# Finer parts for the softmax weights in the two GAT node tails: six parts instead of three, alternating weight buffers, and a shorter lag of node groups behind the tail quads

A Trainium2 kernel in raw Bass, reviewed for correctness before it was run.

## The reference

~~~python
import numpy as np
import jax
import jax.numpy as jnp
def _softmax(x, axis=-1):
    return jax.nn.softmax(x, axis=axis)
def _gelu(x):
    return jax.nn.gelu(x, approximate=True)
def _silu(x):
    return jax.nn.silu(x)
def _sigmoid(x):
    return jax.nn.sigmoid(x)
def _layernorm(x, axis=-1, eps=1e-05):
    m = jnp.mean(x, axis=axis, keepdims=True)
    v = jnp.var(x, axis=axis, keepdims=True)
    return (x - m) / jnp.sqrt(v + eps)
def _scatter_add(tgt, idx, src, axis=0):
    return tgt.at[idx].add(src)
def _segment_sum(src, seg, n):
    return jax.ops.segment_sum(src, seg, n)
kernel_name = 'mk_gnn_resnorm_d2_gnn_r8_cada85'
def setup_inputs(seed: int=0):
    np.random.seed(seed)
    _w = jnp.asarray
    def _rec_inputs():
        import jax
        import jax.numpy as jnp
        _gk = jax.random.key(seed)
        x = -0.0003713 + 1 * jax.random.normal(jax.random.fold_in(_gk, 1), (12500, 128), jnp.float32)
        _s = jax.random.randint(jax.random.fold_in(_gk, 2), (100000,), 0, 12500, jnp.int32)
        _d = jax.random.randint(jax.random.fold_in(_gk, 3), (100000,), 0, 12500, jnp.int32)
        _loop = jnp.arange(12500, dtype=jnp.int32)
        src = jnp.concatenate([_s, _d, _loop])
        dst = jnp.concatenate([_d, _s, _loop])
        _o = jnp.argsort(dst, stable=True)
        src = src[_o]
        dst = dst[_o]
        edge_weight = jax.random.uniform(jax.random.fold_in(_gk, 13), (212500,), jnp.float32, 0.0, 1)
        return (x, src, dst, edge_weight)
    x, src, dst, edge_weight = _rec_inputs()
    def _L0_gnn_setup():
        import jax, jax.numpy as jnp
        import numpy as np
        N_NODES = 12500
        N_EDGES = 75000
        HIDDEN = 128
        HEADS = 4
        HEAD_DIM = HIDDEN // HEADS
        NEG_SLOPE = 0.2
        def gat_conv(x, edge_index, W, att_src, att_dst, bias):
            N = x.shape[0]
            loops = jnp.arange(N, dtype=edge_index.dtype)
            src = jnp.concatenate([edge_index[0], loops])
            dst = jnp.concatenate([edge_index[1], loops])
            h = (x @ W).reshape(N, HEADS, HEAD_DIM)
            a_src = jnp.einsum('nhc,hc->nh', h, att_src)
            a_dst = jnp.einsum('nhc,hc->nh', h, att_dst)
            e = a_src[src] + a_dst[dst]
            e = jnp.where(e > 0, e, NEG_SLOPE * e)
            e_max = jax.ops.segment_max(e, dst, num_segments=N)
            e_max = jnp.where(jnp.isfinite(e_max), e_max, 0.0)
            ex = jnp.exp(e - e_max[dst])
            denom = jax.ops.segment_sum(ex, dst, num_segments=N)
            alpha = ex / (denom[dst] + 1e-16)
            msg = h[src] * alpha[:, :, None]
            out = jax.ops.segment_sum(msg, dst, num_segments=N)
            return out.reshape(N, HIDDEN) + bias
        key = jax.random.key(seed)
        ks = jax.random.split(key, 12)
        s_in = 1.0 / np.sqrt(HIDDEN)
        s_att = 1.0 / np.sqrt(HEAD_DIM)
        inp = {'x': jax.random.normal(ks[0], (N_NODES, HIDDEN), dtype=jnp.float32), 'edge_index': jax.random.randint(ks[1], (2, N_EDGES), 0, N_NODES, dtype=jnp.int64), 'W1': jax.random.normal(ks[2], (HIDDEN, HIDDEN), dtype=jnp.float32) * s_in, 'att_src1': jax.random.normal(ks[3], (HEADS, HEAD_DIM), dtype=jnp.float32) * s_att, 'att_dst1': jax.random.normal(ks[4], (HEADS, HEAD_DIM), dtype=jnp.float32) * s_att, 'bias1': jnp.zeros((HIDDEN,), dtype=jnp.float32), 'W2': jax.random.normal(ks[5], (HIDDEN, HIDDEN), dtype=jnp.float32) * s_in, 'att_src2': jax.random.normal(ks[6], (HEADS, HEAD_DIM), dtype=jnp.float32) * s_att, 'att_dst2': jax.random.normal(ks[7], (HEADS, HEAD_DIM), dtype=jnp.float32) * s_att, 'bias2': jnp.zeros((HIDDEN,), dtype=jnp.float32)}
        return inp
    _L0_gnn_all = _L0_gnn_setup()
    _L0_gnn_in = {k: v for k, v in _L0_gnn_all.items() if k in ('W1', 'att_src1', 'att_dst1', 'bias1', 'W2', 'att_src2', 'att_dst2', 'bias2')}
    del _L0_gnn_all
    def _L1_gnn_setup():
        import jax, jax.numpy as jnp
        import numpy as np
        N_NODES = 6250
        N_EDGES = 100000
        HID = 128
        key = jax.random.key(seed)
        ks = jax.random.split(key, 10)
        s_msg = 1.0 / np.sqrt(2 * HID + 1)
        s_u1 = 1.0 / np.sqrt(2 * HID)
        s_u2 = 1.0 / np.sqrt(HID)
        return {'z': jax.random.normal(ks[0], (N_NODES, HID), dtype=jnp.float32), 'edge_weight': jax.random.uniform(ks[1], (N_EDGES,), dtype=jnp.float32), 'edge_src': jax.random.randint(ks[2], (N_EDGES,), 0, N_NODES), 'edge_dst': jax.random.randint(ks[3], (N_EDGES,), 0, N_NODES), 'Wm': jax.random.normal(ks[4], (2 * HID + 1, HID), dtype=jnp.float32) * s_msg, 'bm': jax.random.normal(ks[5], (HID,), dtype=jnp.float32) * s_msg, 'W1': jax.random.normal(ks[6], (2 * HID, HID), dtype=jnp.float32) * s_u1, 'b1': jax.random.normal(ks[7], (HID,), dtype=jnp.float32) * s_u1, 'W2': jax.random.normal(ks[8], (HID, HID), dtype=jnp.float32) * s_u2, 'b2': jax.random.normal(ks[9], (HID,), dtype=jnp.float32) * s_u2}
    _L1_gnn_all = _L1_gnn_setup()
    _L1_gnn_in = {k: v for k, v in _L1_gnn_all.items() if k in ('Wm', 'bm', 'W1', 'b1', 'W2', 'b2')}
    del _L1_gnn_all
    return {'x': x, 'src': src, 'dst': dst, 'edge_weight': edge_weight, 'L0_gnn_W1': _L0_gnn_in['W1'], 'L0_gnn_att_src1': _L0_gnn_in['att_src1'], 'L0_gnn_att_dst1': _L0_gnn_in['att_dst1'], 'L0_gnn_bias1': _L0_gnn_in['bias1'], 'L0_gnn_W2': _L0_gnn_in['W2'], 'L0_gnn_att_src2': _L0_gnn_in['att_src2'], 'L0_gnn_att_dst2': _L0_gnn_in['att_dst2'], 'L0_gnn_bias2': _L0_gnn_in['bias2'], 'L1_gnn_Wm': _L1_gnn_in['Wm'], 'L1_gnn_bm': _L1_gnn_in['bm'], 'L1_gnn_W1': _L1_gnn_in['W1'], 'L1_gnn_b1': _L1_gnn_in['b1'], 'L1_gnn_W2': _L1_gnn_in['W2'], 'L1_gnn_b2': _L1_gnn_in['b2']}
def reference(x, src, dst, edge_weight, L0_gnn_W1, L0_gnn_att_src1, L0_gnn_att_dst1, L0_gnn_bias1, L0_gnn_W2, L0_gnn_att_src2, L0_gnn_att_dst2, L0_gnn_bias2, L1_gnn_Wm, L1_gnn_bm, L1_gnn_W1, L1_gnn_b1, L1_gnn_W2, L1_gnn_b2):
    import jax
    import jax.numpy as jnp
    def _L0_gnn_ref(x, edge_index, W1, att_src1, att_dst1, bias1, W2, att_src2, att_dst2, bias2):
        import jax, jax.numpy as jnp
        import numpy as np
        N_NODES = 12500
        N_EDGES = 75000
        HIDDEN = 128
        HEADS = 4
        HEAD_DIM = HIDDEN // HEADS
        NEG_SLOPE = 0.2
        def gat_conv(x, edge_index, W, att_src, att_dst, bias):
            N = x.shape[0]
            loops = jnp.arange(N, dtype=edge_index.dtype)
            src = jnp.concatenate([edge_index[0], loops])
            dst = jnp.concatenate([edge_index[1], loops])
            h = (x @ W).reshape(N, HEADS, HEAD_DIM)
            a_src = jnp.einsum('nhc,hc->nh', h, att_src)
            a_dst = jnp.einsum('nhc,hc->nh', h, att_dst)
            e = a_src[src] + a_dst[dst]
            e = jnp.where(e > 0, e, NEG_SLOPE * e)
            e_max = jax.ops.segment_max(e, dst, num_segments=N)
            e_max = jnp.where(jnp.isfinite(e_max), e_max, 0.0)
            ex = jnp.exp(e - e_max[dst])
            denom = jax.ops.segment_sum(ex, dst, num_segments=N)
            alpha = ex / (denom[dst] + 1e-16)
            msg = h[src] * alpha[:, :, None]
            out = jax.ops.segment_sum(msg, dst, num_segments=N)
            return out.reshape(N, HIDDEN) + bias
        x = jax.nn.relu(gat_conv(x, edge_index, W1, att_src1, att_dst1, bias1))
        x = jax.nn.relu(gat_conv(x, edge_index, W2, att_src2, att_dst2, bias2))
        return x
    def _L1_gnn_ref(z, edge_weight, edge_src, edge_dst, Wm, bm, W1, b1, W2, b2):
        import jax, jax.numpy as jnp
        import numpy as np
        N_NODES = 6250
        N_EDGES = 100000
        HID = 128
        n, H = z.shape
        Wd, Ws, ww = (Wm[:H], Wm[H:2 * H], Wm[2 * H])
        msgs = z[edge_dst] @ Wd + z[edge_src] @ Ws + edge_weight[:, None] * ww[None, :] + bm
        agg = jax.ops.segment_max(msgs, edge_dst, num_segments=n)
        deg = jax.ops.segment_sum(jnp.ones_like(edge_weight), edge_dst, num_segments=n)
        agg = jnp.where(deg[:, None] > 0, agg, jnp.zeros((), dtype=z.dtype))
        W1a, W1b = (W1[:H], W1[H:])
        hidden = jax.nn.relu(z @ W1a + agg @ W1b + b1)
        return hidden @ W2 + b2
    edge_index = jnp.stack([src, dst])
    x = _layernorm(x + _L0_gnn_ref(x, edge_index, L0_gnn_W1, L0_gnn_att_src1, L0_gnn_att_dst1, L0_gnn_bias1, L0_gnn_W2, L0_gnn_att_src2, L0_gnn_att_dst2, L0_gnn_bias2), axis=-1)
    x = _layernorm(x + _L1_gnn_ref(x, edge_weight, src, dst, L1_gnn_Wm, L1_gnn_bm, L1_gnn_W1, L1_gnn_b1, L1_gnn_W2, L1_gnn_b2), axis=-1)
    return x
_drawn_inputs = setup_inputs
def setup_inputs(seed=0):
    import zlib
    import numpy as np
    out = dict(_drawn_inputs(seed))
    spreads = {'L0_gnn_bias1': (0.0, 0.1), 'L0_gnn_bias2': (0.0, 0.1)}
    factors = {'edge_weight': 8.0,
     'L0_gnn_att_dst1': 6.88,
     'L0_gnn_att_src2': 8.0,
     'L0_gnn_att_dst2': 26.262}
    for name, (base, spread) in spreads.items():
        noise = np.random.default_rng([zlib.crc32(name.encode()), seed]).standard_normal(out[name].shape)
        drawn = base * np.exp(spread * noise) if base else spread * noise
        out[name] = jnp.asarray(drawn.astype(out[name].dtype))
    for name, factor in factors.items():
        out[name] = (out[name] * factor).astype(out[name].dtype)
    return out
~~~

## The kernel before

This version passed the check below.

Parts that the change does not touch are left out, as marked.

~~~python
import itertools
from contextlib import ExitStack
import concourse.bass as bass
from concourse import mybir
F32 = mybir.dt.float32
I32 = mybir.dt.int32
ALU = mybir.AluOpType
ACT = mybir.ActivationFunctionType
AX_X = mybir.AxisListType.X
ENG = mybir.EngineType
P = 128
HID = 128
HEADS = 4
HD = HID // HEADS
N_NODES = 12500
N_EDGES = 212500
NT = -(-N_NODES // P)
N_PAD = NT * P
LAST_ROWS = N_NODES - (NT - 1) * P
CB = 32
NB = 52
NCH = NB * CB
KB = NCH // P
E_PAD = NCH * P
SC = 4
NS = CB // SC
RING = 5
HW = HD + 1
TW = HEADS * HW
RW = TW + 2 * HEADS
AW = TW + HEADS
QS = 4
UQ = 9
US = UQ * QS
UP = 2 * UQ
SPARE = 24
NQ = NB * UQ + SPARE
UNITS = -(-NQ // UQ)
LAST_Q = NQ - (UNITS - 1) * UQ
NJ = 2048
JB = NJ // P
XW = P + 2
XR = 8
KQ = 32
STEPS = 7
GT = 4
NG = -(-NT // GT)
NH = NT // 2
PARTS = [(0, 32), (32, 64), (64, NT)]
PT = 34
BIG = 1.0e30
SLOPE = 0.2
EPS = 1.0e-5
assert KB * P == NCH and KB <= KQ and HEADS * CB == P and NH * 2 == NT
assert UNITS == NB + 3 and LAST_Q == 6 and NJ >= NQ * QS and NH == NB - 3
def due(value):
    return not isinstance(value, int) or value > 0
def batches(eng, body):
    for b in range(RING):
        body(b, b, 0)
    with eng.Fori(1, NB // RING - 1) as it:
        for r in range(RING):
            body(RING * it + r, r, it)
    for b in range((NB // RING - 1) * RING, NB):
        body(b, b % RING, b // RING)
def before(r, it):
    return (r - 1, it) if r else (RING - 1, it - 1)
def quads_of(u):
    return LAST_Q if isinstance(u, int) and u == UNITS - 1 else UQ
def tiles_of(g):
    return min(GT, NT - g * GT)
def window(j):
    starts = [c + QS * (c // CB) for c in range(NCH)]
    lo = sum(f + NT - 1 <= j * P for f in starts)
    return lo, max(sum(f <= j * P + P - 1 for f in starts), lo + 1)
FIRST_COLS = {"WT": HID, "att": 2 * HEADS, "Wx": RW}
REST_COLS = {"WT": HID, "att": 2 * HEADS, "Wx": RW, "Wz": HID, "WdT": HID, "U1z": HID, "U1a": HID, "U2": HID, "cols": 8, "bias2": HID, "b2": HID}
def columns(widths, name):
    at = sum(w for n, w in itertools.takewhile(lambda e: e[0] != name, widths.items()))
    return slice(at, at + widths[name])
def gnn_program(nc, x, xt, dst_rows, dst_ends, dst_last, d_idx, d_ew, first, rest, out):
    with ExitStack() as ctx:
        def sb(name, shape, dt=F32):
            return ctx.enter_context(nc.sbuf_tensor(name, shape, dt))
        def sem(name):
            return ctx.enter_context(nc.semaphore(name))
        def sems(name, n):
            return [sem(f"{name}{i}") for i in range(n)]
        def dram(name, shape, dt=F32):
            return nc.dram_tensor(name, shape, dt).ap()
        ctx.enter_context(nc.allow_non_contiguous_dma(reason="small index and weight layouts"))
        table = [dram(f"table{l}", [N_PAD, TW]) for l in range(2)]
        ztable = dram("ztable", [N_PAD, HID])
# ... lines 94 to 102 left out
        G = sb("G", [P, RING, CB, RW])
# ... lines 104 to 111 left out
        S = sb("S", [P, RING, QS, P])
# ... lines 113 to 119 left out
        kx = sb("kx", [1, 2, HEADS])
        adst = sb("adst", [P, NT, 2 * HEADS])
        es = sb("es", [P, NT, HEADS])
        has = sb("has", [P, P])
        ident = sb("ident", [P, P])
# ... lines 125 to 142 left out
        ST = ch[:, :, :].rearrange("p (a n) f -> p a (n f)", a=2)
        node_buf = Gf[:, 2 * CB * RW:4 * CB * RW]
        def nb_part(at, n, w):
            return node_buf[:, at:at + n * GT * w].rearrange("p (n t f) -> p n t f", n=n, t=GT)
        xin = node_buf[:, 0:XR * GT * P].rearrange("p (n f) -> p n f", n=XR)
        own = nb_part(0, 3, TW)
        xg = nb_part(3 * GT * TW, 3, HID)
        O = nb_part(3 * GT * (TW + HID), 3, HID)
        XT = node_buf[:, 5120:6144].rearrange("p (n f) -> p n f", n=2)
        HT = nb_part(6144, 4, RW)
        zb_in = nb_part(0, 3, HID)
        OF = nb_part(3072, 4, HID)
        zh_in = node_buf[:, 1536:3072].rearrange("p (n f) -> p n f", n=3)
        Hs = node_buf[:, 6144:7168].rearrange("p (n f) -> p n f", n=2)
        wts = st[:, :, :, :].rearrange("p a s f -> p (a s f)")
        def wt_part(n, k):
            return wts[:, n * PT * HEADS:(n + k) * PT * HEADS].rearrange("p (k t h) -> p k t h", k=k, t=PT)
        w_m, w_x, w_e, w_d, w_a = wt_part(0, 1), wt_part(1, 2), wt_part(3, 2), wt_part(5, 1), wt_part(6, 2)
        lnb = xr[:, :, :, :].rearrange("p a s f -> p (a s f)")
        stats = lnb[:, 0:12 * GT].rearrange("p (n t f) -> p n t f", n=2, t=GT)
        mv = lnb[:, 256:256 + 4 * GT].rearrange("p (n t f) -> p n t f", n=2, t=GT)
        std, rstd, nmr = (lnb[:, at:at + 2 * GT].rearrange("p (n t) -> p n t", n=2) for at in (384, 448, 512))
        has_t = lnb[:, 640:640 + P]
        xrf = [xr[:, n, :, :].rearrange("p s f -> p (s f)") for n in range(3)]
        stf = [st[:, n, :, :].rearrange("p s f -> p (s f)") for n in range(3)]
        ebuf = xrf + [isend[:, 0:512]]
        mbuf = stf + [isend[:, 512:1024]]
        zt_in = isend[:, 1024:1280]
        has_b = isend[:, 1280:1536]
        zh_t = adf[:, 0:256]
        zh_o = adf[:, 256:512]
        def room(at, n):
            return accf[:, at:at + n]
        ends_i = room(0, 2 * NCH).bitcast(I32).rearrange("p (a c) -> p a c", a=2)
        rows_i = room(2 * NCH, KB * XW).bitcast(I32).rearrange("p (k f) -> p k f", k=KB)
# ... lines 178 to 194 left out
        def pb(name, n=512):
            return ctx.enter_context(nc.psum_tensor(name, [P, n], F32))
# ... lines 197 to 199 left out
        ET, MT = bP[:, P:2 * P], bP[:, 2 * P:3 * P]
# ... lines 201 to 217 left out
        exps, v_made, chain = sem("exps"), sem("v_made"), sem("chain")
        s_abs, s_made, sel_done, acc_step = sem("s_abs"), sem("s_made"), sem("sel_done"), sem("acc_step")
        step_in, v_turned, v_added, scanned, s_turned, r_made = (sems("step_in", 4), sem("v_turned"), sem("v_added"), sem("scanned"),
                                                                 sem("s_turned"), sem("r_made"))
# ... lines 222 to 224 left out
        stored = sems("stored", 4)
        wx_made, w_exp, al_made, own_made, o_made = sem("wx_made"), sem("w_exp"), sem("al_made"), sem("own_made"), sem("o_made")
        ln_in, ln_std, ln_made, zt_out, zb_out = sem("ln_in"), sem("ln_std"), sem("ln_made"), sems("zt_out", 2), sems("zb_out", 2)
        has_ps, has_made, has_out = sem("has_ps"), sem("has_made"), sem("has_out")
# ... lines 229 to 235 left out
        B_OF = [11, 11, 10, 10, 10]
        U_OF = [11] * RING
# ... lines 238 to 240 left out
        def unit_landed(l, r, it):
            return it + 1 + l * U_OF[r]
        def quad(l, u, i):
            return l * NQ + UQ * u + i
        def onehots(r, i):
            return (UQ * r + i) % RING
        def in_layer(l, u):
            return l < 2 and (not isinstance(u, int) or u < NB)
        def bank_of(l, u, r, k):
            return W_bank[(UP * r + k) % 5] if in_layer(l, u) else bS[k % 3]
        def acc_before(l):
            return (0, 5 * NQ, 10 * NQ)[l]
        def acc_done(l, u, i, n):
            return acc_before(l) + (5 if l < 2 else 4) * (UQ * u + i) + n
        def groups_after(q):
            return () if q < 7 or q == 22 else (q - 7,) if q < 22 else (15,)
        def part_of(g):
            return 0 if g < 8 else 1 if g < 16 else 2
        def table_rows(t, g, w=None):
            rows = t[g * GT * P:(g * GT + tiles_of(g)) * P, :]
            return rows.rearrange("(t p) f -> p t f", p=P)
        def sync_program(sp):
            def x_load(g):
                if g >= XR:
                    sp.wait_ge(y_made, 2 * (g - XR + 1))
                sp.dma_start(xin[:, g % XR], xt[g]).then_inc(xin_in[g % XR], 16)
            def table_store(phase, to, g):
                n, w = tiles_of(g), TW if phase < 2 else HID
                if phase == 1:
                    sp.wait_ge(pooled, g + 1)
                else:
                    sp.wait_ge(ht_made, phase * NH + min(2 * g + 2, NH))
                sp.dma_start(table_rows(to, g), HT[:, g % 4, 0:n, 0:w]).then_inc(stored[g % 4], 16)
            def idx_load(l, b, r, it):
# ... lines 275 to 278 left out
                sp.dma_start(idx[:, r, :], d_idx[b]).then_inc(idx_in[r], 16)
            sp.dma_start(last_i, dst_last.rearrange("(a n) -> a n", a=1).to_broadcast([P, NCH])).then_inc(in_last, 16)
            for g in range(4):
                x_load(g)
# ... lines 283 to 308 left out
            def mask_load(l, b, r, it):
# ... lines 310 to 316 left out
                sp.dma_start(goes[:, r % 3].rearrange("p a c -> p (a c)"),
                             d_goes.rearrange("b a c -> b (a c)")[bass.ds(b, 1), :].to_broadcast([P, 2 * (CB + 1)])).then_inc(mask_in[r], 16)
            def sel_load(l, u, r, it):
                free = acc_done(l, u - RING, 8, 5 if l < 2 else 4) if not isinstance(u, int) or u >= RING else acc_before(l)
                if due(free):
                    sp.wait_ge(acc_step, free)
                    sp.nop(nofuse=True)
                n = quads_of(u) * QS
# ... lines 325 to 333 left out
            def drel_load(l, u, first, last):
                for i in range(first, min(last, quads_of(u))):
# ... lines 336 to 339 left out
                    rows = d_drel.rearrange("(q s) f -> q (s f)", s=QS)[bass.ds(u * UQ + i, 1)]
                    sp.dma_start(xrf[i % 3], rows.to_broadcast([P, QS * P])).then_inc(xr_in[i % 3], 16)
            def gat_loads(l):
                if l == 0:
# ... lines 344 to 381 left out
            def own_load(phase, g):
                l, n = phase - 1, tiles_of(g)
                if g >= 3:
                    sp.wait_ge(o_made if phase == 1 else ln_in, g - 2)
                sp.dma_start(own[:, g % 3, 0:n], table_rows(table[l], g)).then_inc(own_in[g % 3], 16)
                if phase == 2:
                    if g < NG - 1:
                        sp.dma_start(xg[:, g % 3], x[g * GT * P:(g + 1) * GT * P, :].rearrange("(t p) f -> p t f", p=P)).then_inc(own_in[g % 3], 32)
                    else:
                        full = (NT - 1) * P
                        sp.dma_start(xg[:, g % 3, 0], x[full - P:full, :]).then_inc(own_in[g % 3], 16)
                        sp.dma_start(xg[0:LAST_ROWS, g % 3, 1], x[full:N_NODES, :]).then_inc(own_in[g % 3], 16)
            def z_store(g):
                n, cols = tiles_of(g), slice(g * GT * P, (g * GT + tiles_of(g)) * P)
                sp.wait_ge(xt_made, NG + g + 1)
                sp.dma_start(zt[:, cols], XT[:, g % 2, 0:n * P]).then_inc(zt_out[g % 2], 16)
                sp.dma_start(table_rows(zrow, g), acc[:, g * GT:g * GT + n, 0:HID]).then_inc(zb_out[g % 2], 16)
            def node_loads(phase):
                l = phase - 1
# ... lines 401 to 412 left out
                if phase == 2:
                    sp.wait_ge(has_made, 1)
                    sp.dma_start(has_row, has_t[0:NT, :]).then_inc(has_out, 16)
                    sp.wait_ge(has_out, 16)
                    for n in range(2):
# ... lines 418 to 420 left out
            def max_loads():
                l = 2
                def step_load(b, st_):
                    n, k = NS * b + st_, st_ % 4
                    if due(n - 3):
                        sp.wait_ge(scanned, n - 3)
                        sp.nop(nofuse=True)
                    sp.dma_start(ebuf[k], d_ew.rearrange("(s f) -> s f", f=SC * P)[bass.ds(n, 1)].to_broadcast([P, SC * P])).then_inc(step_in[k], 16)
                    rows = d_neg[bass.ds(n * SC, SC), 0:P].unsqueeze(0).to_broadcast([P, SC, P])
                    sp.dma_start(mbuf[k].rearrange("p (c f) -> p c f", c=SC), rows).then_inc(step_in[k], 16)
                def body(b, r, it):
# ... lines 432 to 437 left out
                    if not isinstance(b, int) or 1 <= b <= NH:
# ... lines 439 to 442 left out
                        hr = has_row.rearrange("(h t) p -> h (t p)", t=2)[bass.ds(b - 1, 1)]
                        sp.dma_start(has_b, hr.to_broadcast([P, 2 * P])).then_inc(zt_got, 16)
                        if due(b - 1):
                            sp.dma_start(zh[:, bass.ds((b - 2) * 2 * P, 2 * P)], zh_o).then_inc(zh_out, 16)
# ... lines 447 to 452 left out
            def final_loads():
# ... lines 454 to 457 left out
                def load(g):
                    n = tiles_of(g)
                    if g >= 3:
                        sp.wait_ge(f_h, g - 2)
                    sp.dma_start(zh_in[:, g % 3, 0:n * P], zh[:, g * GT * P:(g * GT + n) * P]).then_inc(fin_in[g % 3], 16)
                    if g >= 3:
                        sp.wait_ge(f_o, g - 2)
                    sp.dma_start(zb_in[:, g % 3, 0:n], table_rows(zrow, g)).then_inc(fin_in[g % 3], 16)
                def store(g):
                    sp.wait_ge(f_y, g + 1)
                    if g < NG - 1:
                        sp.dma_start(out[g * GT * P:(g + 1) * GT * P, :].rearrange("(t p) f -> p t f", p=P), OF[:, g % 4]).then_inc(out_stored[g % 4], 32)
                    else:
                        full = (NT - 1) * P
                        sp.dma_start(out[full - P:full, :], OF[:, g % 4, 0]).then_inc(out_stored[g % 4], 16)
                        sp.dma_start(out[full:N_NODES, :], OF[0:LAST_ROWS, g % 4, 1]).then_inc(out_stored[g % 4], 16)
# ... lines 474 to 486 left out
        def pool_program(pool):
# ... lines 488 to 498 left out
            def node_tables(g):
                n, w = tiles_of(g), g * GT
                rows = HT[:, g % 4, 0:n]
                pool.wait_ge(ht_made, NH + min(2 * g + 2, NH))
                cols = rows[:, :, 0:TW].rearrange("p t (h f) -> p t h f", h=HEADS)[:, :, :, 0:HD]
                add = bias2b.rearrange("p (h f) -> p h f", h=HEADS).unsqueeze(1).to_broadcast([P, n, HEADS, HD])
                pool.tensor_tensor(cols, cols, add, ALU.add)
                pool.tensor_copy(adst[:, w:w + n, :], rows[:, :, TW:RW]).then_inc(pooled, 1)
            def slot_rows():
                pool.wait_ge(cj_made, 1)
                for j in range(JB):
                    pool.indirect_dma_start(got_i[:, j, :], None, dst_rows,
                                            bass.IndirectOffsetOnAxis(ap=jsm[:, 1, j:j + 1].bitcast(I32), axis=0)).then_inc(grow_in, 16)
            def own_rows(phase, g):
                n, a = tiles_of(g), g * GT
                at = a - PARTS[part_of(g)][0]
                def alpha(k):
                    return w_a[:, k, at:at + n].unsqueeze(3).to_broadcast([P, n, HEADS, HD])
                mine = own[:, g % 3, 0:n].rearrange("p t (h f) -> p t h f", h=HEADS)[:, :, :, 0:HD]
                cells = acc[:, a:a + n, 0:TW].rearrange("p t (h f) -> p t h f", h=HEADS)[:, :, :, 0:HD]
                seen = (1 if phase == 1 else 3) * 16
                base = 0 if phase == 1 else 16 * (NG // 3 + (1 if g % 3 < NG % 3 else 0))
                if g == 0 or part_of(g) != part_of(g - 1):
                    pool.wait_ge(al_made, (phase - 1) * len(PARTS) + part_of(g) + 1)
                if phase == 2:
                    pool.tensor_tensor(cells, cells, alpha(0), ALU.mult)
                pool.wait_ge(own_in[g % 3], base + seen * (g // 3 + 1))
                pool.tensor_tensor(mine, mine, alpha(1), ALU.mult).then_inc(own_made, 1)
            def final_rows(g):
                n = tiles_of(g)
                rows = zb_in[:, g % 3, 0:n]
                pool.wait_ge(fin_in[g % 3], 32 * (g // 3 + 1))
                pool.tensor_tensor(rows, rows, b2b.unsqueeze(1).to_broadcast([P, n, HID]), ALU.add).then_inc(f_zb, 1)
            def edge_gathers(l, from_table, width):
                for n in range(4):
# ... lines 534 to 539 left out
                def body(b, r, it):
                    pool.wait_ge(idx_in[r], 16 * landed(l, r, it))
                    pool.nop(nofuse=True)
                    if l == 0 and isinstance(b, int) and b == RING - 1:
                        pool.wait_ge(drel_out, 16)
                        pool.wait_ge(tp, 10)
                    for c in range(CB):
                        if c % 2 == 0 and (not isinstance(b, int) or b >= RING):
                            pool.wait_ge(sel_done, 2 * quad(l, b - 2, 0) + c // 2 - 3)
                            pool.nop(nofuse=True)
                        if c % 8 == 0 and isinstance(b, int) and b < RING:
                            m = c // 8
                            if l < 2 and pace[4 * b + m]:
                                pool.wait_ge(ex_done, quad(l, 0, pace[4 * b + m]))
                            elif b >= 2 and UQ * (b - 2) + 2 * m > lag:
                                pool.wait_ge(sel_done, 2 * quad(l, b - 2, 2 * m - lag))
                        pool.indirect_dma_start(G[:, r, c, 0:width], None, from_table,
                                                bass.IndirectOffsetOnAxis(ap=idx[:, r, c:c + 1], axis=0)).then_inc(gathered[r], 16)
                batches(pool, body)
# ... lines 559 to 571 left out
        def tensor_program(pe):
# ... lines 573 to 579 left out
            def turn_group(phase, g):
                n, at = tiles_of(g), (phase - 1) * NG + g
                pe.wait_ge(o_made, at + 1)
                if due(at - 1):
                    pe.wait_ge(xt_made, at - 1)
                for j in range(n):
                    t = g * GT + j
# ... lines 587 to 646 left out
            def select_pair(l, u, r, it, k):
# ... lines 648 to 670 left out
                if due(free):
                    pe.wait_ge(acc_step, free)
                w = RW if l < 2 else HID
                for j in range(2):
# ... lines 675 to 737 left out
                    if g < NG:
                        turn_group(phase, g)
                else:
                    if 2 <= g <= NG + 1:
                        multiply_group(phase, g - 2)
                    if 1 <= g <= NG:
                        turn_group(phase, g - 1)
            def node_tail(phase):
                l = phase - 1
                tail_quad(l, 0)
                for q in range(SPARE):
                    if q + 1 < SPARE:
                        tail_quad(l, q + 1)
                    for g in groups_after(q):
                        node_step(phase, g)
                for g in range(16, NG + phase):
                    node_step(phase, g)
                if phase == 2:
                    turn(bE[:, 0:P], has[:, :]).then_inc(has_ps, 1)
            def max_edges():
                l = 2
                def turn_v(b, r, it, s):
                    n = NS * b + s
                    if s == 0:
                        pe.wait_ge(gathered[r], 512 * landed(l, r, it))
                    if due(n - 1):
                        pe.wait_ge(scanned, n - 1)
                    for j in range(SC):
                        tr = turn(Y_bank[s % 2][:, j * P:(j + 1) * P], G[:, r, s * SC + j, 0:HID])
                    tr.then_inc(v_turned, 1)
                def turn_s(b, s):
# ... lines 769 to 781 left out
                def body(b, r, it):
                    pr, pit = before(r, it)
                    some = not isinstance(b, int) or b > 0
                    turn_v(b, r, it, 0)
                    for s in range(NS):
                        if s + 1 < NS:
                            turn_v(b, r, it, s + 1)
                        if some and s < 3:
                            for k in range(12 + 2 * s, 14 + 2 * s):
                                select_pair(l, b - 1, pr, pit, k)
# ... lines 792 to 794 left out
                        turn_s(b, s)
                    if not isinstance(b, int) or 1 <= b <= NH:
                        half_hidden(b)
                pe.wait_ge(ht_made, 3 * NH)
# ... lines 799 to 802 left out
            def final():
                def turn_acc(g):
                    n = tiles_of(g)
                    pe.wait_ge(acc_step, acc_done(2, NB, min(g, SPARE - 1), 4))
                    if g >= 2:
                        pe.wait_ge(f_xt, g - 1)
# ... lines 809 to 845 left out
        def scalar_program(act):
# ... lines 847 to 852 left out
            def turned_rows(phase, g):
                n, at = tiles_of(g) * P, (phase - 1) * NG + g
                act.wait_ge(x_turned, at + 1)
                halves = phase * NH + 2 * (g - 1)
                if g >= 2:
# ... lines 858 to 899 left out
            def gat_edges(l):
                def weights(b, r):
                    n = l * NB + b + 1
                    act.wait_ge(x_made, n)
# ... lines 904 to 948 left out
            def tail_quad(l, q):
                u, i = NB + q // UQ, q % UQ
                select_quad(l, u, u % RING, u // RING, i)
            def part_weights(phase, part):
                a, z = PARTS[part]
                n = (phase - 1) * len(PARTS) + part + 1
                act.wait_ge(wx_made, n)
                act.activation(w_e[:, :, 0:z - a], w_x[:, :, 0:z - a], ACT.Exp).then_inc(w_exp, 1)
            def deviations(g):
                n = tiles_of(g)
                act.wait_ge(ln_in, g + 1)
                act.activation(std[:, g % 2, 0:n], mv[:, g % 2, 0:n, 1], ACT.Sqrt, bias=eps[:, 0:1]).then_inc(ln_std, 1)
            def normalize(g):
                act.wait_ge(ln_made, g + 1)
                for j in range(tiles_of(g)):
                    step = act.activation(acc[:, g * GT + j, 0:HID], O[:, g % 3, j, :], ACT.Identity,
                                          bias=nmr[:, g % 2, j:j + 1], scale=rstd[:, g % 2, j:j + 1])
                step.then_inc(o_made, 1)
            def node_step(phase, g):
                if phase == 1:
# ... lines 969 to 974 left out
                        normalize(g - 1)
                    if 2 <= g <= NG + 1:
                        products(phase, g - 2)
                    if 1 <= g <= NG:
                        turned_rows(phase, g - 1)
                    if g < NG:
                        deviations(g)
            def node_tail(phase):
                l = phase - 1
                tail_quad(l, 0)
                tail_quad(l, 1)
                for q in range(SPARE):
                    if q + 2 < SPARE:
                        tail_quad(l, q + 2)
                    if q == SPARE - 1:
                        part_weights(phase, 2)
                    for g in groups_after(q):
                        node_step(phase, g)
                    if q == 6:
                        part_weights(phase, 0)
                    if q == 14:
                        part_weights(phase, 1)
                for g in range(16, NG + phase):
                    node_step(phase, g)
                if phase == 2:
                    act.wait_ge(has_ps, 1)
                    act.activation(has_t, bE[:, 0:P], ACT.Copy).then_inc(has_made, 1)
            def max_edges():
                l = 2
                def rows(b, r, s):
                    act.wait_ge(s_turned, NS * b + s + 1)
                    act.activation(G[:, r, s * SC:(s + 1) * SC, 0:HID], X_bank[s % 2][:, :].rearrange("p (c f) -> p c f", c=SC),
                                   ACT.Copy).then_inc(r_made, 1)
                def body(b, r, it):
                    pr, pit = before(r, it)
                    some = not isinstance(b, int) or b > 0
                    for s in range(NS):
                        if some and s == 0:
                            select_quad(l, b - 1, pr, pit, 8)
                        if s >= 1:
# ... lines 1015 to 1071 left out
        def vector_program(dve):
# ... lines 1073 to 1119 left out
            vec.tensor_reduce(goes_q[:, 0, 0:KB], neg[:, :, 0:P], AX_X, ALU.min)
            vec.tensor_reduce(goes_q[:, 1, 0:KB], neg[:, :, 1:P + 1], AX_X, ALU.min).then_inc(goes_made, 1)
            link(vec.tensor_tensor(gs[:, 5, 0:NB], gs[:, 4, 0:NB], gs[:, 6, 0:NB], ALU.subtract))
            vec.tensor_copy(gs[:, 7, 0:1], gs[:, 5, 0:1])
# ... lines 1124 to 1159 left out
            for n in range(8):
                dve.wait_ge(tp, 2 + n + 1)
                if n >= 3:
                    dve.wait_ge(nd_out[n % 3], 16 * (n // 3))
                vec.tensor_scalar(Sf[n % 3], bS[(2 + n) % 3][:, :], -1.0, None, ALU.mult).then_inc(tp_used, 1)
            dve.wait_ge(neg_out, 16)
            dve.wait_ge(goes_out, 32)
# ... lines 1167 to 1174 left out
            def select_quad(l, u, r, it, i):
# ... lines 1176 to 1182 left out
                def step(ins):
                    done[0] += 1
                    ins.then_inc(acc_step, 1)
                def last_step():
                    value = acc_done(l, u, i, done[0])
                    if due(value):
                        dve.wait_ge(acc_step, value)
                for k in range(2):
                    bank = bank_of(l, u, r, 2 * i + k)
# ... lines 1192 to 1203 left out
            def gat_edges(l):
# ... lines 1205 to 1254 left out
                def values(b, r, s):
                    rows = G[:, r, s * SC:(s + 1) * SC, 0:TW].rearrange("p c (h f) -> p c h f", h=HEADS)[:, :, :, 0:HD]
                    weights = bP[:, 0:P].rearrange("p (h c) -> p c h", h=HEADS)[:, s * SC:(s + 1) * SC, :]
                    vec.tensor_tensor(rows, rows, weights.unsqueeze(3).to_broadcast([P, SC, HEADS, HD]), ALU.mult).then_inc(v_made, 1)
                for n in range(4):
                    dve.wait_ge(stored[n], 16 * (l + 1) * (NG // 4 + (1 if n == 0 else 0)))
# ... lines 1261 to 1268 left out
                def body(b, r, it):
                    some = not isinstance(b, int) or b > 0
                    pr, pit = before(r, it)
                    count[0] = 0
# ... lines 1273 to 1289 left out
                            select_quad(l, b, r, it, s - 3)
                    select_quad(l, b, r, it, 3)
                    assert count[0] == STEPS
                batches(dve, body)
                for i in range(4, UQ):
                    select_quad(l, NB - 1, (NB - 1) % RING, (NB - 1) // RING, i)
            def tail_quad(l, q):
                u, i = NB + q // UQ, q % UQ
                select_quad(l, u, u % RING, u // RING, i)
            def part_logits(phase, part):
                a, z = PARTS[part]
                n = z - a
                cells = acc[:, a:z, :]
                sums = cells[:, :, 0:TW].rearrange("p t (h f) -> p t h f", h=HEADS)[:, :, :, HD]
                m, own_x, d = w_m[:, 0, 0:n], w_x[:, :, 0:n], w_d[:, 0, 0:n]
                dve.wait_ge(acc_step, acc_done(phase - 1, NB, (6, 14, SPARE - 1)[part], 5))
                if phase == 2:
                    vec.tensor_scalar(has[:, a:z], sums[:, :, 0], 0.5, None, ALU.is_gt)
                link(vec.tensor_scalar(m, sums, 0.5, -BIG, ALU.is_lt, ALU.mult))
                link(vec.tensor_tensor(m, m, cells[:, :, TW:AW], ALU.add))
                link(vec.tensor_tensor(d, m, es[:, a:z, :], ALU.max))
                vec.tensor_tensor(own_x[:, 0], m, d, ALU.subtract)
                vec.tensor_tensor(own_x[:, 1], es[:, a:z, :], d, ALU.subtract).then_inc(wx_made, 1)
            def part_weights(phase, part):
                a, z = PARTS[part]
                n = z - a
                sums = acc[:, a:z, 0:TW].rearrange("p t (h f) -> p t h f", h=HEADS)[:, :, :, HD]
                w, d, al = w_e[:, :, 0:n], w_d[:, 0, 0:n], w_a[:, :, 0:n]
                dve.wait_ge(w_exp, (phase - 1) * len(PARTS) + part + 1)
                link(vec.tensor_tensor(d, sums, w[:, 0], ALU.mult))
                link(vec.tensor_tensor(d, d, w[:, 1], ALU.add))
                link(vec.tensor_scalar(d, d, 1.0e-16, None, ALU.add))
                link(vec.reciprocal(d, d))
                if part and phase == 1:
                    dve.wait_ge(o_made, a // GT)
                vec.tensor_tensor(al[:, 0], w[:, 0], d, ALU.mult)
                vec.tensor_tensor(al[:, 1], w[:, 1], d, ALU.mult).then_inc(al_made, 1)
                if phase == 1:
                    dve.wait_ge(al_made, part + 1)
            def node_rows(g):
                n, a = tiles_of(g), g * GT
                at = a - PARTS[part_of(g)][0]
                def feats(t):
                    return t.rearrange("p t (h f) -> p t h f", h=HEADS)[:, :, :, 0:HD]
                cells, mine = feats(acc[:, a:a + n, 0:TW]), feats(own[:, g % 3, 0:n])
                weights = w_a[:, 0, at:at + n].unsqueeze(3).to_broadcast([P, n, HEADS, HD])
                link(vec.tensor_tensor(cells, cells, weights, ALU.mult))
                dve.wait_ge(own_made, g + 1)
                if g >= 3:
                    dve.wait_ge(x_turned, g - 2)
                to = O[:, g % 3, 0:n].rearrange("p t (h f) -> p t h f", h=HEADS)
                vec.tensor_tensor(to, cells, mine, ALU.add).then_inc(o_made, 1)
            def norm_rows(g):
                n, a = tiles_of(g), g * GT
                def feats(t):
                    return t.rearrange("p t (h f) -> p t h f", h=HEADS)[:, :, :, 0:HD]
                rows = O[:, g % 3, 0:n]
                dve.wait_ge(own_made, NG + g + 1)
                if g >= 3:
                    dve.wait_ge(o_made, NG + g - 2)
                link(vec.tensor_tensor(rows.rearrange("p t (h f) -> p t h f", h=HEADS), feats(acc[:, a:a + n, 0:TW]),
                                       feats(own[:, g % 3, 0:n]), ALU.add))
# ... lines 1352 to 1358 left out
            def norm_scales(g):
                n = tiles_of(g)
                dve.wait_ge(ln_std, g + 1)
                if g >= 2:
                    dve.wait_ge(o_made, NG + g - 1)
                link(vec.reciprocal(rstd[:, g % 2, 0:n], std[:, g % 2, 0:n]))
                vec.scalar_tensor_tensor(nmr[:, g % 2, 0:n], mv[:, g % 2, 0:n, 0], -1.0, rstd[:, g % 2, 0:n],
                                         ALU.mult, ALU.mult).then_inc(ln_made, 1)
            def node_step(phase, g, quads):
                if phase == 1:
                    if g < NG:
                        node_rows(g)
                else:
                    if quads and g >= 1:
                        norm_scales(g - 1)
                    if g < NG:
                        norm_rows(g)
                    if not quads and 1 <= g <= NG:
                        norm_scales(g - 1)
            def node_tail(phase):
                l = phase - 1
                for q in range(SPARE):
                    tail_quad(l, q)
                    if q == SPARE - 1:
                        part_logits(phase, 2)
                    if q == 7:
                        part_weights(phase, 0)
                    if q == 15:
                        part_weights(phase, 1)
                    for g in groups_after(q):
                        node_step(phase, g, True)
                    if q == 6:
                        part_logits(phase, 0)
                    if q == 14:
                        part_logits(phase, 1)
                part_weights(phase, 2)
                for g in range(16, NG + 1):
                    node_step(phase, g, False)
            def max_edges():
                l = 2
                dve.wait_ge(y_made, 3 * NH)
                for n in range(2):
                    dve.wait_ge(zb_out[n], 16 * (NG // 2 + (1 if n == 0 else 0)))
                dve.wait_ge(tp_used, 10)
                vec.memset(accf, 0.0)
                def step_values(b, s):
                    n, bank = NS * b + s, Y_bank[s % 2]
                    dve.wait_ge(v_turned, n + 1)
                    dve.wait_ge(step_in[s % 4], 32 * (2 * b + s // 4 + 1))
                    vec.scalar_tensor_tensor(bank, ebuf[s % 4], wwc, bank, ALU.mult, ALU.add).then_inc(v_added, 1)
                    dve.wait_ge(v_added, n + 1)
                    if due(n - 1):
# ... lines 1411 to 1423 left out
                def body(b, r, it):
                    pr, pit = before(r, it)
                    some = not isinstance(b, int) or b > 0
                    for s in range(NS):
                        step_values(b, s)
                        if some and s < 3:
                            select_quad(l, b - 1, pr, pit, 6 + s)
                        if s >= 3:
                            select_quad(l, b, r, it, s - 3)
                    select_quad(l, b, r, it, 5)
                    if not isinstance(b, int) or 1 <= b <= NH:
                        half_hidden(b)
                batches(dve, body)
# ... lines 1437 to 1532 left out
_INS = ["x", "src", "dst", "edge_weight", "L0_gnn_W1", "L0_gnn_att_src1", "L0_gnn_att_dst1", "L0_gnn_bias1", "L0_gnn_W2",
        "L0_gnn_att_src2", "L0_gnn_att_dst2", "L0_gnn_bias2", "L1_gnn_Wm", "L1_gnn_bm", "L1_gnn_W1", "L1_gnn_b1", "L1_gnn_W2", "L1_gnn_b2"]
def kernel(**inputs):
# ... lines 1536 to 1540 left out
    for name, laid in layouts(*(np.asarray(inputs[name]) for name in _INS)).items():
        a = np.ascontiguousarray(laid)
        arrays[f"in_{name}"] = a
        args.append(nc.dram_tensor(f"in_{name}", a.shape, mybir.dt.from_np(a.dtype), kind="ExternalInput").ap())
    args.append(nc.dram_tensor("out", (N_NODES, HID), F32, kind="ExternalOutput").ap())
# ... lines 1546 to 1548 left out
~~~

## The change

In both GAT tails, the attention weights are computed over six parts of about sixteen tiles instead of three parts of about thirty-two. Part p can start once tail quad 4p+2 is added, so node groups follow the quads at a lag of five rather than seven, with no gap before the last part. The alpha weights alternate between two buffers, so a new part can be written while the previous part's groups still read theirs. More node work then overlaps the spare quads, and less is left after them.

~~~diff
--- before.py
+++ after.py
@@ -45,10 +45,11 @@
 STEPS = 7
 GT = 4
 NG = -(-NT // GT)
 NH = NT // 2
-PARTS = [(0, 32), (32, 64), (64, NT)]
-PT = 34
+PARTS = [(0, 16), (16, 32), (32, 48), (48, 64), (64, 80), (80, NT)]
+PT = 18
+LAG = 5
 BIG = 1.0e30
 SLOPE = 0.2
 EPS = 1.0e-5
 assert KB * P == NCH and KB <= KQ and HEADS * CB == P and NH * 2 == NT
@@ -156,9 +157,9 @@
         Hs = node_buf[:, 6144:7168].rearrange("p (n f) -> p n f", n=2)
         wts = st[:, :, :, :].rearrange("p a s f -> p (a s f)")
         def wt_part(n, k):
             return wts[:, n * PT * HEADS:(n + k) * PT * HEADS].rearrange("p (k t h) -> p k t h", k=k, t=PT)
-        w_m, w_x, w_e, w_d, w_a = wt_part(0, 1), wt_part(1, 2), wt_part(3, 2), wt_part(5, 1), wt_part(6, 2)
+        w_m, w_x, w_e, w_d, w_as = wt_part(0, 1), wt_part(1, 2), wt_part(3, 2), wt_part(5, 1), [wt_part(6, 2), wt_part(8, 2)]
         lnb = xr[:, :, :, :].rearrange("p a s f -> p (a s f)")
         stats = lnb[:, 0:12 * GT].rearrange("p (n t f) -> p n t f", n=2, t=GT)
         mv = lnb[:, 256:256 + 4 * GT].rearrange("p (n t f) -> p n t f", n=2, t=GT)
         std, rstd, nmr = (lnb[:, at:at + 2 * GT].rearrange("p (n t) -> p n t", n=2) for at in (384, 448, 512))
@@ -252,11 +253,15 @@
             return (0, 5 * NQ, 10 * NQ)[l]
         def acc_done(l, u, i, n):
             return acc_before(l) + (5 if l < 2 else 4) * (UQ * u + i) + n
         def groups_after(q):
-            return () if q < 7 or q == 22 else (q - 7,) if q < 22 else (15,)
+            return (q - LAG,) if q >= LAG else ()
         def part_of(g):
-            return 0 if g < 8 else 1 if g < 16 else 2
+            return min(g // 4, len(PARTS) - 1)
+        def part_after(q):
+            return q // 4 if q % 4 == 2 and q // 4 < len(PARTS) - 1 else None
+        def weights_at(q):
+            return q // 4 if q % 4 == 3 and q // 4 < len(PARTS) - 1 else None
         def table_rows(t, g, w=None):
             rows = t[g * GT * P:(g * GT + tiles_of(g)) * P, :]
             return rows.rearrange("(t p) f -> p t f", p=P)
         def sync_program(sp):
@@ -511,8 +516,9 @@
                                             bass.IndirectOffsetOnAxis(ap=jsm[:, 1, j:j + 1].bitcast(I32), axis=0)).then_inc(grow_in, 16)
             def own_rows(phase, g):
                 n, a = tiles_of(g), g * GT
                 at = a - PARTS[part_of(g)][0]
+                w_a = w_as[part_of(g) % 2]
                 def alpha(k):
                     return w_a[:, k, at:at + n].unsqueeze(3).to_broadcast([P, n, HEADS, HD])
                 mine = own[:, g % 3, 0:n].rearrange("p t (h f) -> p t h f", h=HEADS)[:, :, :, 0:HD]
                 cells = acc[:, a:a + n, 0:TW].rearrange("p t (h f) -> p t h f", h=HEADS)[:, :, :, 0:HD]
@@ -749,9 +755,9 @@
                     if q + 1 < SPARE:
                         tail_quad(l, q + 1)
                     for g in groups_after(q):
                         node_step(phase, g)
-                for g in range(16, NG + phase):
+                for g in range(SPARE - LAG, NG + phase):
                     node_step(phase, g)
                 if phase == 2:
                     turn(bE[:, 0:P], has[:, :]).then_inc(has_ps, 1)
             def max_edges():
@@ -986,16 +992,14 @@
                 for q in range(SPARE):
                     if q + 2 < SPARE:
                         tail_quad(l, q + 2)
                     if q == SPARE - 1:
-                        part_weights(phase, 2)
+                        part_weights(phase, len(PARTS) - 1)
                     for g in groups_after(q):
                         node_step(phase, g)
-                    if q == 6:
-                        part_weights(phase, 0)
-                    if q == 14:
-                        part_weights(phase, 1)
-                for g in range(16, NG + phase):
+                    if part_after(q) is not None:
+                        part_weights(phase, part_after(q))
+                for g in range(SPARE - LAG, NG + phase):
                     node_step(phase, g)
                 if phase == 2:
                     act.wait_ge(has_ps, 1)
                     act.activation(has_t, bE[:, 0:P], ACT.Copy).then_inc(has_made, 1)
@@ -1301,9 +1305,9 @@
                 n = z - a
                 cells = acc[:, a:z, :]
                 sums = cells[:, :, 0:TW].rearrange("p t (h f) -> p t h f", h=HEADS)[:, :, :, HD]
                 m, own_x, d = w_m[:, 0, 0:n], w_x[:, :, 0:n], w_d[:, 0, 0:n]
-                dve.wait_ge(acc_step, acc_done(phase - 1, NB, (6, 14, SPARE - 1)[part], 5))
+                dve.wait_ge(acc_step, acc_done(phase - 1, NB, min(4 * part + 2, SPARE - 1), 5))
                 if phase == 2:
                     vec.tensor_scalar(has[:, a:z], sums[:, :, 0], 0.5, None, ALU.is_gt)
                 link(vec.tensor_scalar(m, sums, 0.5, -BIG, ALU.is_lt, ALU.mult))
                 link(vec.tensor_tensor(m, m, cells[:, :, TW:AW], ALU.add))
@@ -1313,16 +1317,16 @@
             def part_weights(phase, part):
                 a, z = PARTS[part]
                 n = z - a
                 sums = acc[:, a:z, 0:TW].rearrange("p t (h f) -> p t h f", h=HEADS)[:, :, :, HD]
-                w, d, al = w_e[:, :, 0:n], w_d[:, 0, 0:n], w_a[:, :, 0:n]
+                w, d, al = w_e[:, :, 0:n], w_d[:, 0, 0:n], w_as[part % 2][:, :, 0:n]
                 dve.wait_ge(w_exp, (phase - 1) * len(PARTS) + part + 1)
                 link(vec.tensor_tensor(d, sums, w[:, 0], ALU.mult))
                 link(vec.tensor_tensor(d, d, w[:, 1], ALU.add))
                 link(vec.tensor_scalar(d, d, 1.0e-16, None, ALU.add))
                 link(vec.reciprocal(d, d))
-                if part and phase == 1:
-                    dve.wait_ge(o_made, a // GT)
+                if part >= 2 and phase == 1:
+                    dve.wait_ge(o_made, a // GT - 4)
                 vec.tensor_tensor(al[:, 0], w[:, 0], d, ALU.mult)
                 vec.tensor_tensor(al[:, 1], w[:, 1], d, ALU.mult).then_inc(al_made, 1)
                 if phase == 1:
                     dve.wait_ge(al_made, part + 1)
@@ -1331,9 +1335,9 @@
                 at = a - PARTS[part_of(g)][0]
                 def feats(t):
                     return t.rearrange("p t (h f) -> p t h f", h=HEADS)[:, :, :, 0:HD]
                 cells, mine = feats(acc[:, a:a + n, 0:TW]), feats(own[:, g % 3, 0:n])
-                weights = w_a[:, 0, at:at + n].unsqueeze(3).to_broadcast([P, n, HEADS, HD])
+                weights = w_as[part_of(g) % 2][:, 0, at:at + n].unsqueeze(3).to_broadcast([P, n, HEADS, HD])
                 link(vec.tensor_tensor(cells, cells, weights, ALU.mult))
                 dve.wait_ge(own_made, g + 1)
                 if g >= 3:
                     dve.wait_ge(x_turned, g - 2)
@@ -1379,21 +1383,18 @@
                 l = phase - 1
                 for q in range(SPARE):
                     tail_quad(l, q)
                     if q == SPARE - 1:
-                        part_logits(phase, 2)
-                    if q == 7:
-                        part_weights(phase, 0)
-                    if q == 15:
-                        part_weights(phase, 1)
+                        part_logits(phase, len(PARTS) - 1)
+                    if weights_at(q) is not None:
+                        part_weights(phase, weights_at(q))
                     for g in groups_after(q):
                         node_step(phase, g, True)
-                    if q == 6:
-                        part_logits(phase, 0)
-                    if q == 14:
-                        part_logits(phase, 1)
-                part_weights(phase, 2)
-                for g in range(16, NG + 1):
+                    if part_after(q) is not None:
+                        part_logits(phase, part_after(q))
+                for g in range(SPARE - LAG, NG + 1):
+                    if g == 4 * (len(PARTS) - 1):
+                        part_weights(phase, len(PARTS) - 1)
                     node_step(phase, g, False)
             def max_edges():
                 l = 2
                 dve.wait_ge(y_made, 3 * NH)
~~~

## The check

The check is the build for the chip, then a run in the instruction-level simulator with its race detector on. The run must end, and the outputs must be finite and agree with the reference within bounds. The ways it can end:

A. it passes
B. a data race: two accesses to the same memory (SBUF, PSUM or DRAM) that nothing orders, a PSUM bank conflict among them
C. a semaphore race: a wait that different increments can meet, or an increment or clear that is not ordered with a wait and can change what the wait sees
D. deadlock or hang: instructions wait on each other for ever, whether the build finds the cycle, the simulator stops, or the run times out
E. NaN or inf turns up in an output or on the way
F. wrong values: finite, but they differ from the reference by more than the check allows
G. a read of memory that was never written or still holds another tile's data, or an access out of bounds
H. the build refuses the kernel: no space, an operand or instruction that the hardware rules do not allow, or a check of the builder such as low-precision accumulation
I. the chip stops the program with an error

## The review, before the run

**Space.** `PT = 18` covers the widest part, (80, 98). `wts` now uses 10·18·4 = 720 columns, against 8·34·4 = 1088 before. It is a subset of the old footprint in `st`, so later users of `st` meet nothing new.

**Group and part map.** `part_of(g) = min(g // 4, 5)` puts groups 0–3, 4–7, …, 20–24 in parts starting at tiles 0, 16, …, 80. The largest `at + n` is 16 + 2 = 18. Quads 5..23 issue groups 0..18, and the trailing loops start at `SPARE - LAG` = 19 on PE, ACT and DVE. No group is skipped or repeated.

**Alternating `w_as`.**
- Phase 1: part p overwrites the buffer of part p−2 after `dve.wait_ge(o_made, a // GT - 4)`, that is 4, 8, 12, 16. Those values mean that every reader group of part p−2 has finished, Pool included, because `node_rows` waits on `own_made` before it increments `o_made`.
- At q = 11 DVE has already issued groups 0..5, so the wait for 4 can be met.
- Phase 2: there is no `o_made` wait. DVE has already passed `own_made >= NG + g + 1` for g up to 5, 9, 13 and 19 when it writes parts 2, 3, 4 and 5. Parts 0 and 1 follow all of phase 1's `own_made`.

**Single buffers `w_m, w_x, w_e, w_d`.** DVE runs logits(p) at q = 4p+2, weights(p) at 4p+3 and logits(p+1) at 4p+6. The last part runs logits at 23 and weights before group 20. Each reuse follows the `w_exp` wait.

**Counts.** `wx_made`, `w_exp` and `al_made` advance by six per phase, and every visible wait that runs in both phases uses `len(PARTS)`. ACT takes the parts in the same order as DVE.

**Deadlock.** ACT blocks on part p at q = 4p+2 after preparing quad q+2. PE stays one quad ahead. DVE's logits need only quad q. Pool needs part g//4 at q = 3, 7, 11, 15, 19, and the matching groups come at q = 5, 9, 13, 17, 21. No cycle appears.

**Are the tiles final when the logits read them?** This is the least trusted place. The last chunk starts at slot 1663 + 4·51 = 1867, so tile t is final by slot 1867 + t. Tail quad q ends at slot 1872 + 4q + 3, so it covers t ≤ 4q + 8.
- Parts 0..4 end at tile 16p + 15, and q = 4p + 2 covers up to 16p + 16. They are safe.
- Part 5 ends at tile 97, and quad 22 reaches only tile 96. It needs quad 23.
- The old wait used `(6, 14, SPARE - 1)[part]`, so the last part waited for quad 23. The new one is `min(4 * part + 2, SPARE - 1)`, and at part = 5 this is min(22, 23) = 22. The wait is five `acc_step` increments short.

DVE issues `tail_quad(l, 23)` immediately before `part_logits(phase, 5)`, but program order is not enough. The Trainium skill page on VectorE says that a same-engine read after write without a semaphore can read stale data. The kernel follows that rule with `link`, with `last_step()` and with the old wait itself. `last_step()` covers only steps already issued, so the final step of quad 23 has no visible wait after it.

The first op of `part_logits` reads `sums` of `acc[:, 80:98]` (in phase 2, `has` reads it first). With this data the tail's padding slots belong to the last chunk, and their tile is most likely clamped to 97. An add of zeros there is still a write to `acc[:, 97]`, unordered with the read. The values would probably be unchanged, so a race report is likelier than a mismatch.

**Remaining doubt.** The add lines of `select_quad` are not shown. If quad 23's last step wrote only columns `TW:AW`, or a dummy tile, the first `link` would order the rest and the run would pass.

Numerics: the formula is unchanged.

A 15%, B 75%, C 2%, D 3%, E 1%, F 2%, G 1%, H 1%, I 0%.

Forecast: B.

## The result

The version failed with a data race.

~~~text
RaceCondition: Single-core race (core 0)
READ(acc) without proper synchronization with prior op WRITE(acc) which is DVE instruction #4265, but this READ is only synchronized with DVE instructions through #4264.
Prior Instruction I-71298 : DVE TensorTensor out=[dt.float32@acc_set:R[DVE_tmp_71301][[13328, 128], [1, 136]]] in=[dt.float32@acc_set:R[DVE_tmp_71301][[13328, 128], [1, 136]], dt.float32@bS2_set+140:[[512, 128], [1, 136]]] op=AluOpType.add  update:S[acc_step]++1
Current Instruction I-71304 : DVE TensorScalarPtr wait:S[acc_step]>=2455 out=[dt.float32@st_set:[[1536, 128], [1, 72]]] in=[dt.float32@acc_set+10912:[[13328, 128], [136, 18], [33, 4]], 0.5, -1000000000000000000000000000000] op0=AluOpType.is_lt reverse0=False op1=AluOpType.mult reverse1=False apply_transpose=False is_tensor_scalar_addr=False is_scalar_tensor_tensor=False is_tensor_tensor_scan=False negate_second_output=False  update:S[dve_step]++1
~~~

## The repair

A later version passed the same check. Against the failing version:

~~~diff
--- before.py
+++ after.py
@@ -1300,19 +1300,19 @@
             def tail_quad(l, q):
                 u, i = NB + q // UQ, q % UQ
                 select_quad(l, u, u % RING, u // RING, i)
             def part_logits(phase, part):
                 a, z = PARTS[part]
                 n = z - a
                 cells = acc[:, a:z, :]
                 sums = cells[:, :, 0:TW].rearrange("p t (h f) -> p t h f", h=HEADS)[:, :, :, HD]
                 m, own_x, d = w_m[:, 0, 0:n], w_x[:, :, 0:n], w_d[:, 0, 0:n]
-                dve.wait_ge(acc_step, acc_done(phase - 1, NB, min(4 * part + 2, SPARE - 1), 5))
+                dve.wait_ge(acc_step, acc_done(phase - 1, NB, SPARE - 1 if part == len(PARTS) - 1 else 4 * part + 2, 5))
                 if phase == 2:
                     vec.tensor_scalar(has[:, a:z], sums[:, :, 0], 0.5, None, ALU.is_gt)
                 link(vec.tensor_scalar(m, sums, 0.5, -BIG, ALU.is_lt, ALU.mult))
                 link(vec.tensor_tensor(m, m, cells[:, :, TW:AW], ALU.add))
                 link(vec.tensor_tensor(d, m, es[:, a:z, :], ALU.max))
                 vec.tensor_tensor(own_x[:, 0], m, d, ALU.subtract)
                 vec.tensor_tensor(own_x[:, 1], es[:, a:z, :], d, ALU.subtract).then_inc(wx_made, 1)
             def part_weights(phase, part):
                 a, z = PARTS[part]
~~~

## Why

The fault is the wait that guards the last part's read in `part_logits`:

`dve.wait_ge(acc_step, acc_done(phase - 1, NB, min(4 * part + 2, SPARE - 1), 5))`

There are now six parts, so the last is part 5, and `4 * 5 + 2` is 22. `SPARE - 1` is 23, so the `min` never takes its second argument. The last part therefore waits on tail quad 22. The old tuple `(6, 14, SPARE - 1)[part]` gave quad 23.

In semaphore values, `acc_done` for layer 0 is 5·(9·52 + i) + n. With i = 22 and n = 5 it is 2455, the value in the tool's `wait:S[acc_step]>=2455`. With i = 23 it is 2460, which is also 5·`NQ`, the end of the layer.

In code order, `node_tail` at q = 23 runs `tail_quad(l, q)` and then `part_logits(phase, len(PARTS) - 1)`. Both run on DVE. Quad 23 raises `acc_step` from 2455 to 2460, so a wait for 2455 covers none of its five steps.

The message says the read is ordered through DVE instruction #4264 and that the unordered write is #4265. So the DVE instructions before that write are ordered with the read, and the reported write is not; whether it is the last of the quad's five steps is not shown. This agrees with `last_step()`, which can cover only steps already issued; where `select_quad` calls it is in lines left out.

The operands fix both sides:
- **Read.** `acc_set+10912` is 80·136 + 32. With `[136, 18], [33, 4]` it is the `sums` view of tiles 80 to 97. This is the first op on `acc` in phase 1, `link(vec.tensor_scalar(m, sums, 0.5, -BIG, ALU.is_lt, ALU.mult))`.
- **Write.** It is a 136-wide add, one whole `AW` row, at a register-held offset. Its source is `bS2_set+140`. Tail quad 23 is u = 54, i = 5, so its second pair has k = 11, and `bS[11 % 3]` is `bS[2]`. The offset 140 is `RW`, so this is the pair's second slot, the last slot of the quad.

The repair changes only the quad index in that wait:

`SPARE - 1 if part == len(PARTS) - 1 else 4 * part + 2`

Part 5 now waits for 2460 in phase 1, and for 4920 instead of 4915 in phase 2. Parts 0 to 4 keep their values. The new wait names the completion of the reported write itself, so it cures the fault and does not merely hide it. It cannot hang on itself, because DVE has issued quad 23 by then. Nothing else in the failing version was altered, and the check then passed. The alternating buffers, the lag and the other waits are therefore not part of the fault.

Phase 2 had the same short wait, with the `has` read first. The run stopped in phase 1, so a report from phase 2 is not shown.

The evidence does not settle which tile the register held, nor whether the add changed any value. The last slot is 1967, and by the review's count tile 97 is final by slot 1964. It may be a padding slot that adds zeros.

## On a chip

It could do harm: the Trainium skill's VectorE page reports that a same-engine read with no semaphore after the write can return stale data. Harm here also needs the last add to change one of the columns read, and nothing shown settles that. No chip run is shown.

## The review in hindsight

The review was right. The deciding step was putting numbers into the new index: "at part = 5 this is min(22, 23) = 22", set beside the old tuple's 23. It then refused to let DVE program order stand in for a semaphore, and named the final step of quad 23 as the one with no visible wait.

Its remaining doubt was that the last step might write only `TW:AW` or a dummy tile. The tool's `[1, 136]` output rules out the narrow write for the reported step, which covers a full row. The register offset leaves the tile itself unstated. The suggestion that padding slots are clamped to tile 97 is still unproved.

The wait was five increments short, as it said, but the message places the unordered write one instruction past the covered ones. The review's remark on `last_step()` would account for that difference.

## What to carry to other kernels

When a table of wait targets becomes a formula, evaluate it for every index and compare the last entry with the old table. A `min` clamp that never binds can be a sign that the special last case was lost. For a read that follows its producer on the same VectorE queue, check that the awaited value includes the producer's final increment, because program order alone does not make the write visible.
